# A change to a kernel

A Trainium2 kernel in raw Bass. Each change is traced through the code before it is run; then its result is given, and at the end why.

## The inputs

From the reference program:

~~~python
kernel_name = 'mk_vit_tower_d4_tok_img768_r4_85742b'
~~~

The reference program's inputs, by name, type and shape:

~~~text
x: float32 [64, 64, 64, 3]
L0_tok_W: float32 [768, 192]
L0_tok_b: float32 [192]
L0_tok_pos_emb: float32 [16, 192]
L0_attn_delay_weights: int32 [1, 192]
L0_attn_membrane_potentials: float32 [1, 192]
L0_attn_decay_constant: float32 []
L0_attn_Wq: float32 [192, 192]
L0_attn_Wk: float32 [192, 192]
L0_attn_Wv: float32 [192, 192]
L0_attn_Wo: float32 [192, 192]
L0_attn_bo: float32 [192]
L0_ffn_router_w: float32 [8, 192]
L0_ffn_router_b: float32 [8]
L0_ffn_expert_w: float32 [8, 192, 192]
L0_ffn_expert_b: float32 [8, 192]
L1_attn_Wqkv: float32 [576, 192]
L1_attn_Wproj: float32 [192, 192]
L1_attn_bproj: float32 [192]
L1_attn_s_q: float32 []
L1_attn_s_k: float32 []
L1_attn_s_v: float32 []
L1_attn_s_attn: float32 []
L1_attn_s_after: float32 []
L1_ffn_attn_q: float32 [4, 192, 768]
L1_ffn_attn_k: float32 [4, 192, 768]
L1_ffn_attn_v: float32 [4, 192, 768]
L1_ffn_attn_o: float32 [4, 768, 192]
L1_ffn_ffn_wi: float32 [4, 192, 768]
L1_ffn_ffn_wo: float32 [4, 768, 192]
L1_ffn_ln1: float32 [4, 192]
L1_ffn_ln2: float32 [4, 192]
L1_ffn_ln_f: float32 [192]
L1_ffn_rel_emb: float32 [32, 12]
L1_ffn_gate_w: float32 [2, 192, 8]
L1_ffn_moe_w1: float32 [2, 8, 192, 768]
L1_ffn_moe_w2: float32 [2, 8, 768, 192]
L2_attn_Wq: float32 [192, 192]
L2_attn_bq: float32 [192]
L2_attn_Wk: float32 [192, 192]
L2_attn_bk: float32 [192]
L2_attn_Wv: float32 [192, 192]
L2_attn_bv: float32 [192]
L2_attn_Wo: float32 [192, 192]
L2_attn_bo: float32 [192]
L2_ffn_Wr: float32 [16, 192]
L2_ffn_W1: float32 [16, 192, 768]
L2_ffn_b1: float32 [16, 768]
L2_ffn_W2: float32 [16, 768, 192]
L2_ffn_b2: float32 [16, 192]
L3_attn_wq: float32 [192, 192]
L3_attn_bq: float32 [192]
L3_attn_wk: float32 [192, 192]
L3_attn_bk: float32 [192]
L3_attn_wv: float32 [192, 192]
L3_attn_bv: float32 [192]
L3_attn_wo: float32 [192, 192]
L3_attn_bo: float32 [192]
L3_ffn_router_w: float32 [16, 192]
L3_ffn_w1: float32 [192, 3072]
L3_ffn_w2: float32 [3072, 192]
~~~

## The kernel

This version passes the check below. Parts that the changes do not touch are left out, as marked.

~~~python
from contextlib import ExitStack
import concourse.bass as bass
from concourse import mybir
import numpy as np
ALU = mybir.AluOpType
ACT = mybir.ActivationFunctionType
# ... lines 7 to 12 stand in the diff
TOK = BATCH * SEQ
NT = TOK // P
CH = 96
HALF = 512
PATCH_CHUNKS = 8
FF = 768
FC = FF // P
HEADS = 12
HPU = 3
# ... lines 22 to 27 stand in the diff
def allocate(nc, ctx):
    k = Kern()
    k.nc = nc
    def sb(name, shape, dt=F32):
        return ctx.enter_context(nc.sbuf_tensor(name, shape, dt))
    def sem(name):
        return ctx.enter_context(nc.semaphore(name))
    k.bank = [ctx.enter_context(nc.psum_tensor(f"bank{i}", [P, HALF], F32)) for i in range(8)]
    k.h = sb("h", [P, NT, DIM])
    k.z = sb("z", [P, NT, DIM])
    k.xn = sb("xn", [P, NT, DIM])
# ... lines 39 to 44 left out
    k.lnw = sb("lnw", [CH, 2])
    k.ident = sb("ident", [P, P])
# ... lines 47 to 50 left out
    k.headmask = sb("headmask", [CH, 2, 6])
    k.rope = sb("rope", [CH, 4, SEQ])
    k.before = [sb(f"before{n}", [P, n_e, n_e]) for n, n_e in enumerate((8, 16, 16))]
    k.scal = sb("scal", [P, 8])
    k.feat = sb("feat", [CH, 9, 2])
    k.bias = sb("bias", [P, DIM])
    k.logits = sb("logits", [P, NT, 16])
    k.ex = sb("ex", [P, NT, 16])
    k.cw = sb("cw", [P, NT, 16])
    k.cwT = sb("cwT", [16, TOK])
    k.bout = sb("bout", [16, DIM])
    k.rb = sb("rb", [P, 16])
    k.wr = sb("wr", [CH, 2, 16])
    k.red = sb("red", [P, 4, NT])
# ... lines 65 to 70 stand in the diff
    k.wA = sb("wA", [P, 6 * FF])
# ... lines 72 to 78 stand in the diff
        k.sems.append(s)
# ... lines 80 to 86 stand in the diff
    assert len(k.sem_range) == len(nums)
    return k
def end_phase(k):
    k.nc.all_engine_barrier(sems_to_clear=k.sem_range)
def issue_loads(sp, k, loads):
    for dst, src in loads:
        sp.dma_start(dst, src).then_inc(k.loaded, 16)
    if loads:
        sp.wait_ge(k.loaded, 16 * len(loads))
def chain(eng, sem):
    count = [0]
    def link(ins, n=1):
        count[0] += 1
        ins.then_inc(sem, 1)
        eng.wait_ge(sem, count[0])
    return link
def load_phase(k, loads):
    with k.nc.Block(no_gpsimd_drain=True) as block:
        @block.sync
# ... lines 106 to 112 stand in the diff
            for j in range(HPU):
# ... lines 114 to 119 stand in the diff
    with nc.Block(no_gpsimd_drain=True) as block:
        @block.sync
        def _(sp):
            issue_loads(sp, k, loads)
        @block.tensor
        def _(pe):
            for t in range(NT):
                for c in range(PATCH_CHUNKS):
                    mm = pe.matmul(k.bank[t][:, 0:DIM], patches[:, c, t * P:(t + 1) * P], w[:, c, :],
                                   start=(c == 0), stop=(c == PATCH_CHUNKS - 1))
                mm.then_inc(k.turned, 1)
        @block.vector
        def _(dve):
            link = chain(dve, k.dve_step)
            link(dve.tensor_tensor(pos[:], pos[:], k.bias[:], ALU.add))
            for t in range(NT):
                dve.wait_ge(k.turned, t + 1)
                dve.tensor_tensor(k.h[:, t, :], k.bank[t][:, 0:DIM], pos[:], ALU.add)
    end_phase(k)
def norm_stats(k, dve, link, src, eps, rms):
# ... lines 140 to 146 left out
    if rms:
        link(dve.tensor_tensor(k.var[:], mean, mean, ALU.mult))
        link(dve.tensor_tensor(k.var[:], k.var[:], var, ALU.add))
        dve.tensor_scalar(k.var[:], k.var[:], eps, None, ALU.add).then_inc(k.std_in, 1)
    else:
        dve.tensor_scalar(k.var[:], var, eps, None, ALU.add).then_inc(k.std_in, 1)
    dve.wait_ge(k.std_out, 1)
    link(dve.reciprocal(k.rstd[:], k.std[:]))
def norm_phase(k, src, eps, rms=False, dst=None, loads=()):
# ... lines 156 to 161 left out
    with nc.Block(no_gpsimd_drain=True) as block:
        @block.sync
        def _(sp):
            issue_loads(sp, k, loads)
        @block.scalar
        def _(act):
            act.wait_ge(k.std_in, 1)
            act.activation(k.std[:], k.var[:], ACT.Sqrt).then_inc(k.std_out, 1)
            for n in range(2):
                act.wait_ge(k.turned, 4 * (n + 1))
                if rms:
                    act.activation(out_T(0, n), bank_of(0, n), ACT.Copy, scale=k.lnw[:, 0:1])
                else:
                    act.activation(out_T(0, n), bank_of(0, n), ACT.Copy)
        @block.vector
        def _(dve):
            link = chain(dve, k.dve_step)
            norm_stats(k, dve, link, src, eps, rms)
            for t in range(NT):
                if rms:
                    ins = dve.tensor_scalar(k.xn[:, t, :], src[:, t, :], k.rstd[:, t:t + 1], None, ALU.mult)
                else:
                    ins = dve.tensor_scalar(k.xn[:, t, :], src[:, t, :], k.mv[:, t, 0:1], k.rstd[:, t:t + 1],
                                            ALU.subtract, ALU.mult)
                ins.then_inc(k.normed, 1)
            for n in range(2):
                dve.wait_ge(k.turned, 4 * (n + 1))
# ... lines 189 to 193 left out
        def _(pe):
            for t in range(NT):
                pe.wait_ge(k.normed, t + 1)
                for c in range(2):
                    mm = pe.transpose(k.bank[2 * (t // 4) + c][0:CH, (t % 4) * P:(t % 4 + 1) * P],
                                      k.xn[:, t, c * CH:(c + 1) * CH], k.ident[:])
                mm.then_inc(k.turned, 1)
    end_phase(k)
def final_norm_phase(k, eps):
    with k.nc.Block(no_gpsimd_drain=True) as block:
        @block.scalar
        def _(act):
            act.wait_ge(k.std_in, 1)
            act.activation(k.std[:], k.var[:], ACT.Sqrt).then_inc(k.std_out, 1)
        @block.vector
        def _(dve):
            link = chain(dve, k.dve_step)
            norm_stats(k, dve, link, k.z, eps, True)
            for t in range(NT):
                last = dve.scalar_tensor_tensor(k.xn[:, t, :], k.z[:, t, :], k.rstd[:, t:t + 1], k.bias[:],
                                                ALU.mult, ALU.mult)
            link(last)
            dve.tensor_tensor(k.h[:], k.h[:], k.xn[:], ALU.add)
    end_phase(k)
def attention_phase(k, units, width, dim, units_per_bank, heads_in, score, masks, value, ctx_out, prep=None,
# ... lines 219 to 228 left out
    with nc.Block(no_gpsimd_drain=True) as block:
        @block.sync
        def _(sp):
            issue_loads(sp, k, loads)
        @block.gpsimd
        def _(pool):
            if prep is not None:
                for u in range(units):
                    if u >= 3:
                        pool.wait_ge(k.scores, u - 2)
                    prep(pool, u, kmask[u % 3]).then_inc(k.masked_k, 1)
# ... lines 240 to 272 left out
        def _(act):
            for u in range(units):
                act.wait_ge(k.max_done, u + 1)
                if u >= P_RING:
                    act.wait_ge(k.p_turned, u - P_RING + 1)
                for j in range(width):
                    ins = act.activation(pbuf[u % P_RING][:, j * P:(j + 1) * P], s_bank(u)[:, j * P:(j + 1) * P],
                                         ACT.Exp, bias=k.nmax[:, u, j:j + 1], accum_out=k.rsum[:, u, j:j + 1])
                ins.then_inc(k.exp_done, 1)
        @block.vector
        def _(dve):
            link = chain(dve, k.dve_step)
            for s in range(units + 4):
# ... lines 286 to 296 left out
                if u >= 0 and u % units_per_bank == units_per_bank - 1:
                    b = u // units_per_bank
                    first = b * units_per_bank
# ... lines 300 to 305 left out
def out_projection_phase(k, tiles, chunks, rows, ctx, w, dst, bias, loads=()):
    nc = k.nc
    per_bank = min(chunks, 3)
    nb = chunks // per_bank
    def turn_bank(i, c):
        return k.bank[(i % 2) * nb + c // per_bank][0:rows, (c % per_bank) * P:(c % per_bank + 1) * P]
    with nc.Block(no_gpsimd_drain=True) as block:
        @block.sync
        def _(sp):
            issue_loads(sp, k, loads)
        @block.gpsimd
        def _(pool):
            if bias is not None:
                for t in tiles:
                    pool.tensor_tensor(dst[:, t, :], dst[:, t, :], bias[:], ALU.add).then_inc(k.pool_step, 1)
# ... lines 321 to 350 left out
        def _(dve):
            for i, t in enumerate(tiles):
                if bias is not None:
                    dve.wait_ge(k.pool_step, i + 1)
                dve.wait_ge(k.pv_done, i + 1)
                dve.tensor_tensor(dst[:, t, :], k.bank[4 + i % 2][:, 0:DIM], dst[:, t, :],
                                  ALU.add).then_inc(k.evacuated_v, 1)
# ... lines 358 to 366 left out
def narrow_heads_attention(k, qT, kT, v, maskb, ctx, loads=()):
# ... lines 368 to 379 left out
def rope_projection_phase(k, w, biases, rope, qT, kT, v, loads=()):
# ... lines 381 to 386 left out
    with nc.Block(no_gpsimd_drain=True) as block:
        @block.sync
        def _(sp):
            issue_loads(sp, k, loads)
# ... lines 391 to 422 left out
        def _(pool):
            for i, (which, m, n) in enumerate(jobs):
                pool.wait_ge(k.evacuated_v, 2 * i + 2)
                pool.tensor_tensor((qT, kT)[which][:, m, n * HALF:(n + 1) * HALF], k.tmp[i % 2][0:CH, 0, :],
                                   k.tmp[i % 2][0:CH, 1, :], ALU.add).then_inc(k.pool_step, 1)
    end_phase(k)
def delay_bits_phase(k, delays, mem):
    with k.nc.Block(no_gpsimd_drain=True) as block:
# ... lines 431 to 446 left out
def delay_phase(k, dT, loads):
    steps = (16, 8, 4, 2, 1)
    widths = (31, 23, 19, 17, 16)
    with k.nc.Block(no_gpsimd_drain=True) as block:
        @block.sync
        def _(sp):
            issue_loads(sp, k, loads)
        @block.scalar
        def _(act):
            for i in range(5):
                for c in range(2):
                    if i:
                        act.wait_ge(k.evacuated_v, 2 * (i - 1) + c + 1)
                    act.activation(k.moved[:, c, :, 0:widths[i]],
                                   k.xe[:, c, :, steps[i]:steps[i] + widths[i]], ACT.Copy,
                                   scale=k.bit[:, i, c:c + 1]).then_inc(k.evacuated_a, 1)
        @block.vector
        def _(dve):
            for i in range(5):
                for c in range(2):
                    dve.wait_ge(k.evacuated_a, 2 * i + c + 1)
                    stay = k.xe[:, c, :, 0:widths[i]]
                    out = stay if i < 4 else dT[:, c, :].rearrange("p (b s) -> p b s", s=SEQ)
                    dve.scalar_tensor_tensor(out, stay, k.nbit[:, i, c:c + 1], k.moved[:, c, :, 0:widths[i]],
                                             ALU.mult, ALU.add).then_inc(k.evacuated_v, 1)
    end_phase(k)
def l0_projection_phase(k, w, dT, qT, kT, v):
    jobs = [(which, m, n) for which in range(2) for m in range(2) for n in range(2)]
    with k.nc.Block(no_gpsimd_drain=True) as block:
        @block.tensor
        def _(pe):
            for i, (which, m, n) in enumerate(jobs):
# ... lines 479 to 481 left out
                mm.then_inc(k.turned, 1)
            for t in range(NT):
# ... lines 484 to 487 left out
                mm.then_inc(k.turned, 1)
        @block.scalar
        def _(act):
            for i, (which, m, n) in enumerate(jobs):
                if i == 4:
                    act.wait_ge(k.half_sum, 1)
                act.wait_ge(k.turned, i + 1)
                src = k.bank[i][0:CH, :]
# ... lines 496 to 498 left out
                else:
                    act.activation(kT[:, m, n * HALF:(n + 1) * HALF], src, ACT.Identity, scale=float(DIM ** -0.5),
                                   bias=k.mp[:, m:m + 1]).then_inc(k.evacuated_a, 1)
        @block.vector
        def _(dve):
# ... lines 504 to 510 left out
            dve.tensor_scalar(k.mp[:], k.mp[:], 0.1, None, ALU.mult).then_inc(k.half_sum, 1)
            for i in range(NT // 2):
                dve.wait_ge(k.turned, len(jobs) + 2 * i + 2)
                dve.tensor_copy(v[:, 2 * i:2 * i + 2, :].rearrange("p t d -> p (t d)"), k.bank[i][:, 0:2 * DIM])
    end_phase(k)
def l0_attention(k, qT, kT, v, ctx):
# ... lines 517 to 521 left out
                               kT[:, c, t * P:(t + 1) * P], start=False, stop=(j == 1 and c == 1))
        return mm
    def ctx_out(b, bank, inv):
        return (bank.rearrange("p (t d) -> p t d", t=2), ctx[:, 2 * b:2 * b + 2, :],
                inv.rearrange("p u j -> p (u j)").unsqueeze(2).broadcast_to([P, 2, DIM]))
# ... lines 527 to 533 stand in the diff
    with nc.Block(no_gpsimd_drain=True) as block:
        @block.sync
        def _(sp):
            issue_loads(sp, k, loads)
        @block.tensor
        def _(pe):
            for t in range(NT):
                for c in range(2):
# ... lines 542 to 547 stand in the diff
                    mm = pe.transpose(k.bank[1 + t // 4][0:n_e, (t % 4) * P:(t % 4 + 1) * P], cw[:, t, :],
                                      k.ident[:])
                mm.then_inc(k.turned, 1)
        @block.scalar
        def _(act):
            act.wait_ge(k.std_in, 1)
            act.activation(ex, ex, ACT.Exp).then_inc(k.std_out, 1)
            if want_T:
                act.wait_ge(k.turned, 2)
                for n in range(2):
                    act.activation(k.cwT[0:n_e, n * HALF:(n + 1) * HALF], k.bank[1 + n][0:n_e, :], ACT.Copy)
        @block.vector
        def _(dve):
            link = chain(dve, k.dve_step)
            dve.wait_ge(k.turned, 1)
# ... lines 563 to 574 left out
            a, b = (x[:].rearrange("p (t e f) -> p t e f", t=NT, f=n_e) for x in
                    (k.rank_a[:, 0:NT * n_e * n_e], k.rank_b[:, 0:NT * n_e * n_e]))
            dve.tensor_tensor(a, other, mine, ALU.is_gt)
            link(dve.tensor_tensor(b, other, mine, ALU.is_equal))
# ... lines 579 to 584 stand in the diff
            if norm != "all":
                link(dve.tensor_reduce(k.red[:, 2, :], cw, AX_X, ALU.add))
            if norm == "probs":
                link(dve.scalar_tensor_tensor(k.red[:, 2, :], k.red[:, 1, :], 1e-9, k.red[:, 2, :],
                                              ALU.mult, ALU.add))
            den = k.red[:, 1, :] if norm == "all" else k.red[:, 2, :]
# ... lines 591 to 596 stand in the diff
    with k.nc.Block(no_gpsimd_drain=True) as block:
        @block.sync
        def _(sp):
            issue_loads(sp, k, loads)
        @block.tensor
        def _(pe):
            i = 0
            for t in range(NT):
                for p in range(pairs + 1):
                    if i >= 8:
                        pe.wait_ge(k.evacuated_v, i - 7)
# ... lines 608 to 614 left out
                    mm.then_inc(k.turned, 1)
                    i += 1
        @block.vector
        def _(dve):
            link = chain(dve, k.dve_step)
            i = 0
            for t in range(NT):
                for p in range(pairs + 1):
                    dve.wait_ge(k.turned, i + 1)
                    if p == 0:
                        link(dve.tensor_tensor(k.h[:, t, :], k.bank[i % 8][:, 0:DIM], k.h[:, t, :], ALU.add))
                    else:
                        for s in range(2):
                            e = 2 * (p - 1) + s
                            link(dve.scalar_tensor_tensor(k.h[:, t, :], k.bank[i % 8][:, s * DIM:(s + 1) * DIM],
                                                          k.cw[:, t, e:e + 1], k.h[:, t, :], ALU.mult, ALU.add))
# ... lines 631 to 655 stand in the diff
    units = 2 * slots
    n_g = len(groups)
    per_bank = min(n_g, 2)
    banks = 4 * (n_g // per_bank)
# ... lines 660 to 662 left out
    def first(pe, r, u):
# ... lines 664 to 666 left out
        for m in range(FC):
            g = (r * units + u) * FC + m
            pe.wait_ge(k.hid_step, g + 1)
# ... lines 670 to 672 left out
            mm.then_inc(k.l1_done, 1)
    def second(pe, r, u):
        s = u // 2
        pe.wait_ge(k.hid_step, 4 + (r * units + u + 1) * FC)
        for t in range(4):
            for b in range(n_g // per_bank):
                i = t * (n_g // per_bank) + b
                pe.wait_ge(k.acc_step, start - 4 * per_bank + ((r * units + u) * banks + i + 1) * per_bank)
# ... lines 681 to 686 left out
                mm.then_inc(k.l2_done, 1)
    with nc.Block(no_gpsimd_drain=True) as block:
        @block.sync
        def _(sp):
            for s in range(slots):
                sp.sem_inc(k.w_loaded[s], 16)
            if rounds > 1:
                with sp.Fori(0, rounds - 1) as r:
                    for s in range(slots):
                        sp.wait_ge(k.acc_step, start + (r * units + 2 * (s + 1)) * unit_steps)
                        w1, w2, b1 = expert(2 * r + 2 + s)
                        sp.dma_start(k.w1[s][:], w1).then_inc(k.w_loaded[s], 16)
                        sp.dma_start(k.w2[s][:], w2).then_inc(k.w_loaded[s], 16)
# ... lines 700 to 705 stand in the diff
                first(pe, r, 0)
                for u in range(units):
                    if u + 1 < units:
                        first(pe, r, u + 1)
# ... lines 710 to 716 left out
        def _(act):
            act.sem_inc(k.hid_step, 4)
            def body(r):
                for u in range(units):
                    act.wait_ge(k.acc_step, (r * units + u + 1) * unit_steps)
                    for m in range(FC):
                        act.wait_ge(k.l1_done, (r * units + u) * FC + m + 1)
                        src = k.bank[(u * FC + m) % 4][:]
                        if use_b1:
                            ins = act.activation(k.hT[u % 2][:, m, :], src, func, bias=k.b1[u // 2][:, m:m + 1])
                        else:
                            ins = act.activation(k.hT[u % 2][:, m, :], src, func)
                        ins.then_inc(k.hid_step, 1)
# ... lines 730 to 735 left out
        def _(dve):
            dve.sem_inc(k.acc_step, start)
            def body(r):
                for u in range(units):
                    for t in range(4):
                        tile = 4 * (u % 2) + t
                        for b in range(n_g // per_bank):
                            i = t * (n_g // per_bank) + b
                            dve.wait_ge(k.l2_done, (r * units + u) * banks + i + 1)
                            for j in range(per_bank):
                                step = ((r * units + u) * banks + i) * per_bank + j
                                dve.wait_ge(k.acc_step, start + step - (3 if n_g == 1 else 0))
                                src = k.bank[4 + (u * banks + i) % 4][:, j * DIM:(j + 1) * DIM]
                                out = dst[:, tile, :]
                                if weighted:
                                    col = (slots * r + u // 2) * n_g + b * per_bank + j
                                    ins = dve.scalar_tensor_tensor(out, src, k.cw[:, tile, bass.ds(col, 1)], out,
                                                                   ALU.mult, ALU.add)
                                else:
                                    ins = dve.tensor_tensor(out, src, out, ALU.add)
                                ins.then_inc(k.acc_step, 1)
# ... lines 757 to 762 left out
def quant_projection_phase(k, w, qi, ki, vi, loads=()):
    jobs = [(which, m, n) for which in range(2) for m in range(2) for n in range(2)]
    total = len(jobs) + NT // 2
    def place(i):
# ... lines 767 to 771 left out
    with k.nc.Block(no_gpsimd_drain=True) as block:
        @block.sync
        def _(sp):
            issue_loads(sp, k, loads)
        @block.tensor
        def _(pe):
            for i in range(total):
                if i >= 8:
                    pe.wait_ge(k.evacuated_v, i - 7)
# ... lines 781 to 794 left out
        def _(dve):
            link = chain(dve, k.dve_step)
            link(dve.reciprocal(k.rscal[:], k.scal[:, 0:6]))
            for i in range(total):
                bank, rows, cols, col, _ = place(i)
# ... lines 800 to 809 left out
        def _(pool):
            for i in range(total):
                _, rows, cols, _, dst = place(i)
                pool.wait_ge(k.quant_a, i + 1)
                pool.tensor_scalar(dst, k.tmp[i % 2][0:rows, 1, 0:cols], -ROUND, None, ALU.add).then_inc(k.pool_step, 1)
    end_phase(k)
def quant_attention_phase(k, qi, ki, vi, ctx, loads=()):
    nc = k.nc
    units = 4 * NT
    with nc.Block(no_gpsimd_drain=True) as block:
        @block.sync
        def _(sp):
            issue_loads(sp, k, loads)
        @block.gpsimd
        def _(pool):
            for u in range(units):
                t, g = u // 4, u % 4
                h0 = HPU * (g % 2)
                if u >= 3:
                    pool.wait_ge(k.scores, u - 2)
                q = qi[:, g // 2, t * P:(t + 1) * P].unsqueeze(1).broadcast_to([CH, HPU, P])
                mask = k.headmask[:, 0, h0:h0 + HPU].unsqueeze(2).broadcast_to([CH, HPU, P])
                pool.tensor_tensor(k.kmaskb[u % 3][:], q, mask, ALU.mult).then_inc(k.masked_k, 1)
# ... lines 833 to 856 left out
        def _(act):
            act.wait_ge(k.half_sum, 1)
            for u in range(units):
                act.wait_ge(k.scores, u + 1)
                if u >= 2:
                    act.wait_ge(k.max_done, u - 1)
                act.activation(k.tmp[u % 2][:, 0, 0:HPU * P], k.bank[u % 4][:, 0:HPU * P], ACT.Copy,
                               scale=k.qscale[:, 0:1]).then_inc(k.exp_done, 1)
        @block.vector
        def _(dve):
# ... lines 867 to 875 left out
            def quantise(u):
                a, b = k.tmp[u % 2][:, 0, 0:HPU * P], k.tmp[u % 2][:, 1, 0:HPU * P]
                dve.wait_ge(k.exp_done, u + 1)
                ins = dve.scalar_tensor_tensor(b, a, k.rscal[:, C_SATTN:C_SATTN + 1], blk, ALU.mult, ALU.mult)
# ... lines 880 to 901 left out
def t5_bias_phase(k, bias16, full):
    with k.nc.Block(no_gpsimd_drain=True) as block:
# ... lines 904 to 917 left out
def t5_projection_phase(k, w, qT, kT, v, loads=()):
    jobs = [(which, m, n) for n in range(2) for which in range(2) for m in range(FC)]
    total = len(jobs) + 2 * NT
    with k.nc.Block(no_gpsimd_drain=True) as block:
        @block.sync
        def _(sp):
            issue_loads(sp, k, loads)
        @block.tensor
        def _(pe):
            for i in range(total):
                if i >= 8:
                    pe.wait_ge(k.evacuated_a if i % 2 == 0 else k.evacuated_v, (i - 8) // 2 + 1)
# ... lines 930 to 939 left out
                mm.then_inc(k.turned, 1)
        def evacuate(eng, parity, copy, done):
            for i in range(parity, total, 2):
                eng.wait_ge(k.turned, i + 1)
                if i < len(jobs):
                    which, m, n = jobs[i]
                    ins = copy((qT, kT)[which][:, m, n * HALF:(n + 1) * HALF], k.bank[i % 8][:])
                else:
                    t = (i - len(jobs)) // 2
                    ins = copy(v[:, t, parity * FF // 2:(parity + 1) * FF // 2], k.bank[i % 8][:, 0:FF // 2])
                ins.then_inc(done, 1)
        @block.scalar
        def _(act):
            evacuate(act, 0, lambda o, i: act.activation(o, i, ACT.Copy), k.evacuated_a)
        @block.vector
        def _(dve):
            evacuate(dve, 1, dve.tensor_copy, k.evacuated_v)
    end_phase(k)
def t5_attention(k, qT, kT, v, loads=()):
# ... lines 959 to 968 left out
    def masks(u):
        _, m0, odd = parts(u)
        first = 2 * m0 + odd
# ... lines 972 to 976 left out
    def ctx_out(b, bank, inv):
        t, m0 = b // 2, 3 * (b % 2)
        dst = qT[:, m0:m0 + 3, t * P:(t + 1) * P].rearrange("p m (o d) -> p o m d", o=2)
        return (bank.rearrange("p (o m d) -> p o m d", o=2, m=3), dst,
                inv.unsqueeze(3).broadcast_to([P, 2, 3, 64]))
    attention_phase(k, 4 * NT, HPU, 64, 2, None, score, masks, value, ctx_out, loads=loads)
# ... lines 983 to 992 stand in the diff
            return [(wA6, a[name][:, 0:5]), (woA, a[name][:, 5]), (k.bias[:], a[bias_name])]
        def expert_slots(w1, w2, b1, base=0):
            loads = []
            for s in range(2):
                loads += [(k.w1[s][:], w1(base + s)), (k.w2[s][:], w2(base + s))]
                if b1 is not None:
                    loads.append((k.b1[s][:], b1(base + s)))
            return loads
        with stage() as st:
            patches = tensor(st, "patches", [CH, PATCH_CHUNKS, TOK])
# ... lines 1003 to 1015 stand in the diff
            with stage() as sub:
                k.xe = tensor(sub, "xe", [CH, 2, BATCH, 3 * SEQ])
                k.moved = tensor(sub, "moved", [CH, 2, BATCH, 31])
                k.shift = tensor(sub, "shift", [CH, 2])
# ... lines 1020 to 1072 left out
        with stage() as st:
# ... lines 1074 to 1082 left out
            with nc.Fori(0, 2) as r:
                for j in range(2):
# ... lines 1085 to 1102 left out
                                             wo5, k.z, None)
                    with stage() as sub:
                        k.hT = [tensor(sub, f"t5_hT{j}{i}", [P, FC, HALF]) for i in range(2)]
                        k.rank_a = tensor(sub, f"t5_ra{j}", [P, NT * 64])
# ... lines 1107 to 1119 stand in the diff
            return store(k, out)
        for level in (2, 3):
            with stage() as st:
                qT = tensor(st, f"l{level}_qT", [CH, 2, TOK])
# ... lines 1124 to 1138 left out
            if stop <= 2 * level + 1:
                return store(k, out)
            with stage() as st:
                with stage() as sub:
# ... lines 1143 to 1162 stand in the diff
                return store(k, out)
def t5_start_phase(k):
    with k.nc.Block(no_gpsimd_drain=True) as block:
        @block.vector
        def _(dve):
            dve.tensor_copy(k.z[:], k.xn[:])
    end_phase(k)
def store(k, out):
    with k.nc.Block(no_gpsimd_drain=True) as block:
        @block.sync
        def _(sp):
            sp.dma_start(out, k.h[:]).then_inc(k.stored, 16)
            sp.wait_ge(k.stored, 16)
# ... lines 1176 to 1183 left out
def rows(v):
    v = np.asarray(v).reshape(1, -1)
    return np.repeat(v, P, axis=0)
def columns(v):
    return np.asarray(v).reshape(2, CH).T
def lay_out(i):
# ... lines 1190 to 1192 left out
    a["patches"] = x.transpose(1, 0, 2)
    a["wtok"] = i["L0_tok_W"].reshape(PATCH_CHUNKS, CH, DIM).transpose(1, 0, 2)
    a["pos"] = np.concatenate([i["L0_tok_pos_emb"]] * (P // SEQ), axis=0)
    a["btok"] = rows(i["L0_tok_b"])
# ... lines 1197 to 1202 stand in the diff
    a["headmask"] = np.stack([head, head * np.float32(0.25)], axis=1)
    pos = np.arange(SEQ, dtype=np.float32)
    inv2 = (1.0 / 10000.0 ** (np.arange(0, 16, 2, dtype=np.float32) / 16)).astype(np.float32)
    ang2 = pos[None, :] * inv2[:, None]
# ... lines 1207 to 1267 left out
    w1, w2 = i["L3_ffn_w1"][:, cols], i["L3_ffn_w2"][cols]
# ... lines 1269 to 1283 left out
~~~

## The check

Each version is built for the chip and then run in the instruction-level simulator with its race detector on. The run must end, and the outputs must be finite and agree with the reference within bounds. A version can fail by a data race, a semaphore race, a deadlock, NaN or inf, wrong values, a read of memory that it has not written, or a refusal by the build. The simulator fills memory that was never written with NaN and refuses most reads of bytes that still belong to an earlier tile.

## Change 1, to the kernel above

~~~diff
--- before.py
+++ after.py
@@ -7,6 +7,7 @@
 F32 = mybir.dt.float32
 BF16 = mybir.dt.bfloat16
 I32 = mybir.dt.int32
+U32 = mybir.dt.uint32
 AX_X = mybir.AxisListType.X
 P = 128
 BATCH, SEQ, DIM = 64, 16, 192
@@ -22,6 +23,10 @@
 BIG = 2.0 ** 100
 ROUND = 1.5 * 2.0 ** 23
 S_RING, PT_RING, O_RING, P_RING = 3, 2, 3, 3
+X_SLOTS, W_SLOTS, O_SLOTS = 3, 3, 3
+def blocks_for(n_e):
+    return (2 * TOK + n_e * (P - 1)) // P
+NB_MAX = blocks_for(16)
 C_DECAY, C_SQ, C_SK, C_SV, C_SATTN, C_SAFTER = range(6)
 class Kern:
     pass
@@ -65,6 +70,19 @@
     k.nmax = sb("nmax", [P, 32, HPU])
     k.rsum = sb("rsum", [P, 32, HPU])
     k.rinv = sb("rinv", [P, 32, HPU])
+    k.tri = sb("tri", [P, P], BF16)
+    k.onesb = sb("onesb", [P, P], BF16)
+    k.iota = sb("iota", [P, NB_MAX])
+    k.sel = sb("sel", [P, 2, NT, 16])
+    k.selb = sb("selb", [P, NT * 16], BF16)
+    k.base = sb("base", [P, NT, 16])
+    k.picked = sb("picked", [P, 2, NT, 16])
+    k.plan = sb("plan", [P, 4, 16])
+    k.place = sb("place", [P, 2, NT])
+    k.place_i = sb("place_i", [P, 2, NT], U32)
+    k.gate = sb("gate", [P, 2, NT])
+    k.owner_f = sb("owner_f", [P, NB_MAX])
+    k.owner = sb("owner", [P, NB_MAX], I32)
     k.w1 = [sb(f"w1_{s}", [CH, 2, FF]) for s in range(2)]
     k.w2 = [sb(f"w2_{s}", [P, FC, DIM]) for s in range(2)]
     k.b1 = [sb(f"b1_{s}", [P, FC]) for s in range(2)]
@@ -72,7 +90,11 @@
     names = ("loaded", "dve_step", "pool_step", "normed", "std_in", "std_out", "turned", "evacuated_a",
              "evacuated_v", "scores", "max_done", "exp_done", "p_turned", "pt_copied", "pv_done", "o_copied",
              "masked_k", "l1_done", "hid_step", "l2_done", "acc_step", "w_free0", "w_free1",
-             "w_loaded0", "w_loaded1", "half_sum", "quant_a", "stored")
+             "w_loaded0", "w_loaded1", "half_sum", "quant_a", "stored", "sent", "owner_known",
+             "rows_turned", "rows_copied", "counted", "chosen")
+    names += tuple(f"x_loaded{i}" for i in range(X_SLOTS))
+    names += tuple(f"w1_loaded{i}" for i in range(W_SLOTS)) + tuple(f"w2_loaded{i}" for i in range(W_SLOTS))
+    names += tuple(f"row_in{t}" for t in range(NT)) + tuple(f"back{o}" for o in range(O_SLOTS))
     k.sems = []
     for n in names:
         s = sem(n)
@@ -80,7 +102,11 @@
     (k.loaded, k.dve_step, k.pool_step, k.normed, k.std_in, k.std_out, k.turned, k.evacuated_a,
      k.evacuated_v, k.scores, k.max_done, k.exp_done, k.p_turned, k.pt_copied, k.pv_done, k.o_copied,
      k.masked_k, k.l1_done, k.hid_step, k.l2_done, k.acc_step, w_free0, w_free1,
-     w_loaded0, w_loaded1, k.half_sum, k.quant_a, k.stored) = k.sems
+     w_loaded0, w_loaded1, k.half_sum, k.quant_a, k.stored, k.sent, k.owner_known,
+     k.rows_turned, k.rows_copied, k.counted, k.chosen, *rest) = k.sems
+    k.x_loaded, rest = rest[:X_SLOTS], rest[X_SLOTS:]
+    k.w1_loaded, k.w2_loaded, rest = rest[:W_SLOTS], rest[W_SLOTS:2 * W_SLOTS], rest[2 * W_SLOTS:]
+    k.row_in, k.back = rest[:NT], rest[NT:]
     k.w_free, k.w_loaded = [w_free0, w_free1], [w_loaded0, w_loaded1]
     nums = [s.num for s in k.sems]
     k.sem_range = range(min(nums), max(nums) + 1)
@@ -106,7 +132,7 @@
         def _(sp):
             issue_loads(sp, k, loads)
     end_phase(k)
-def masks_phase(k, causal01):
+def masks_phase(k, causal01, tri01, zero):
     with k.nc.Block(no_gpsimd_drain=True) as block:
         @block.vector
         def _(dve):
@@ -114,6 +140,15 @@
                 dve.tensor_scalar(k.maskb[:, j, :], k.blk[:, j, :], -1.0, BIG, ALU.add, ALU.mult)
                 dve.tensor_scalar(k.causalb[:, j, :], causal01[:], -1.0, BIG, ALU.add, ALU.mult)
             dve.tensor_copy(k.identb[:], k.ident[:])
+            dve.tensor_copy(k.tri[:], tri01[:])
+            dve.memset(k.onesb[:], 1.0)
+            dve.memset(zero[:], 0.0).then_inc(k.dve_step, 1)
+        @block.sync
+        def _(sp):
+            sp.wait_ge(k.dve_step, 1)
+            sp.dma_start(k.rows_in.rearrange("(b p) d -> p b d", p=P),
+                         zero[:].unsqueeze(1).broadcast_to([P, NB_MAX, DIM])).then_inc(k.stored, 16)
+            sp.wait_ge(k.stored, 16)
     end_phase(k)
 def embed_phase(k, patches, w, pos, loads):
     nc = k.nc
@@ -527,7 +562,7 @@
     attention_phase(k, NT // 2, 2, DIM, 1, None, score,
                     lambda u: [k.maskb[:, 0:2, :].rearrange("p j q -> p (j q)")],
                     lambda u, j: v[:, 2 * u + j, :], ctx_out)
-def router_phase(k, n_e, top, norm, before, has_bias, want_T, loads=()):
+def router_phase(k, n_e, top, norm, before, has_bias, want_T, loads=(), sparse=False):
     nc = k.nc
     lg, ex = k.logits[:, :, 0:n_e], k.ex[:, :, 0:n_e]
     cw = k.cw[:, :, 0:n_e]
@@ -542,6 +577,17 @@
                     mm = pe.matmul(k.bank[0][:, t * n_e:(t + 1) * n_e], k.xT[:, c, t * P:(t + 1) * P],
                                    k.wr[:, c, 0:n_e], start=(c == 0), stop=(c == 1))
             mm.then_inc(k.turned, 1)
+            if sparse:
+                pe.wait_ge(k.chosen, 1)
+                for t in range(NT):
+                    mm = pe.matmul(k.bank[4][:, 0:n_e], k.onesb[:], k.selb[:, t * n_e:(t + 1) * n_e],
+                                   start=(t == 0), stop=(t == NT - 1))
+                mm.then_inc(k.counted, 1)
+                width = NT * n_e
+                for s in range(NT):
+                    mm = pe.matmul(k.bank[3][:, s * n_e:width], (k.onesb if s else k.tri)[:],
+                                   k.selb[:, 0:width - s * n_e], start=(s == 0), stop=(s == NT - 1))
+                mm.then_inc(k.counted, 1)
             if want_T:
                 pe.wait_ge(k.normed, 1)
                 for t in range(NT):
@@ -579,6 +625,12 @@
             link(dve.tensor_tensor(b, b, earlier, ALU.mult))
             link(dve.tensor_tensor(a, a, b, ALU.add))
             link(dve.tensor_reduce(cw, a, AX_X, ALU.add))
+            if sparse:
+                dve.tensor_scalar(k.selb[:, 0:NT * n_e].rearrange("p (t e) -> p t e", e=n_e), cw, float(top), None,
+                                  ALU.is_lt).then_inc(k.chosen, 1)
+                for c in range(2):
+                    link(dve.tensor_scalar(k.sel[:, c, :, 0:n_e], cw, float(c), None, ALU.is_equal))
+                plan_blocks(k, dve, link, n_e, before)
             dve.wait_ge(k.std_out, 1)
             link(dve.tensor_reduce(k.red[:, 1, :], ex, AX_X, ALU.add))
             link(dve.scalar_tensor_tensor(cw, cw, float(top), ex, ALU.is_lt, ALU.mult))
@@ -591,6 +643,178 @@
             link(dve.reciprocal(k.red[:, 3, :], den))
             dve.tensor_tensor(cw, cw, k.red[:, 3, :].unsqueeze(2).broadcast_to([P, NT, n_e]),
                               ALU.mult).then_inc(k.normed, 1)
+            if sparse:
+                dve.wait_ge(k.normed, 1)
+                for c in range(2):
+                    link(dve.tensor_tensor(k.picked[:, c, :, 0:n_e], k.sel[:, c, :, 0:n_e], cw, ALU.mult))
+                    link(dve.tensor_reduce(k.gate[:, c, :], k.picked[:, c, :, 0:n_e], AX_X, ALU.add))
+    end_phase(k)
+def plan_blocks(k, dve, link, n_e, before):
+    nb = blocks_for(n_e)
+    used, first, end = (k.plan[:, i, 0:n_e] for i in range(3))
+    dve.wait_ge(k.counted, 1)
+    link(dve.tensor_scalar(used, k.bank[4][:, 0:n_e], 1.0 / P, (P - 1.0) / (2 * P), ALU.mult, ALU.add))
+    link(dve.tensor_scalar(used, used, ROUND, None, ALU.add))
+    link(dve.tensor_scalar(used, used, -ROUND, None, ALU.add))
+    square = k.rank_a[:, 0:n_e * n_e].rearrange("p (e f) -> p e f", f=n_e)
+    link(dve.tensor_tensor(square, used.unsqueeze(1).broadcast_to([P, n_e, n_e]), before[:], ALU.mult))
+    link(dve.tensor_reduce(first, square, AX_X, ALU.add))
+    dve.wait_ge(k.counted, 2)
+    base = k.base[:, :, 0:n_e]
+    link(dve.scalar_tensor_tensor(base, first.unsqueeze(1).broadcast_to([P, NT, n_e]), float(P),
+                                  k.bank[3][:, 0:NT * n_e].rearrange("p (t e) -> p t e", e=n_e), ALU.mult, ALU.add))
+    for c in range(2):
+        link(dve.tensor_tensor(k.picked[:, c, :, 0:n_e], k.sel[:, c, :, 0:n_e], base, ALU.mult))
+        link(dve.tensor_reduce(k.place[:, c, :], k.picked[:, c, :, 0:n_e], AX_X, ALU.add))
+    link(dve.tensor_copy(k.place_i[:], k.place[:]))
+    link(dve.tensor_tensor(end, first, used, ALU.add))
+    passed = k.rank_b[:, 0:nb * n_e].rearrange("p (b e) -> p b e", e=n_e)
+    link(dve.tensor_tensor(passed, end.unsqueeze(1).broadcast_to([P, nb, n_e]),
+                           k.iota[:, 0:nb].unsqueeze(2).broadcast_to([P, nb, n_e]), ALU.is_le))
+    link(dve.tensor_reduce(k.owner_f[:, 0:nb], passed, AX_X, ALU.add))
+    link(dve.tensor_scalar(k.owner[:, 0:nb], k.owner_f[:, 0:nb], float(n_e - 1), None, ALU.min))
+def send_rows(pool, k):
+    for c in range(2):
+        for t in range(NT):
+            pool.indirect_dma_start(k.rows_in, bass.IndirectOffsetOnAxis(ap=k.place_i[:, c, t:t + 1], axis=0),
+                                    k.xn[:, t, :], None).then_inc(k.sent, 16)
+    pool.wait_ge(k.sent, 16 * 2 * NT)
+def expert_blocks_phase(k, n_e, func, dst, expert, use_b1=False, send=False, bias=False):
+    nc = k.nc
+    nb = blocks_for(n_e)
+    extra = 1 if send else 0
+    with nc.Block(no_gpsimd_drain=True) as block:
+        @block.sync
+        def _(sp):
+            for b in range(nb):
+                s, x = b % W_SLOTS, b % X_SLOTS
+                e = sp.value_load(k.owner[0:1, b:b + 1], min_val=0, max_val=n_e - 1)
+                w1, w2, b1 = expert(e)
+                if b >= W_SLOTS:
+                    sp.wait_ge(k.l1_done, 2 * (b - W_SLOTS + 1))
+                    if use_b1:
+                        sp.wait_ge(k.hid_step, b - W_SLOTS + 1)
+                sp.dma_start(k.ew1[s][:], w1).then_inc(k.w1_loaded[s], 16)
+                if use_b1:
+                    sp.dma_start(k.eb1[s][:], b1).then_inc(k.w1_loaded[s], 16)
+                if send and b == 0:
+                    sp.wait_ge(k.owner_known, 1)
+                if b >= X_SLOTS:
+                    sp.wait_ge(k.rows_turned, b - X_SLOTS + 1)
+                sp.dma_start(k.xg[x][:], k.rows_in[b * P:(b + 1) * P, :]).then_inc(k.x_loaded[x], 16)
+                if b >= W_SLOTS:
+                    sp.wait_ge(k.l2_done, b - W_SLOTS + 1)
+                sp.dma_start(k.ew2[s][:], w2).then_inc(k.w2_loaded[s], 16)
+        @block.gpsimd
+        def _(pool):
+            if send:
+                send_rows(pool, k)
+                pool.sem_inc(k.owner_known, 1)
+            for b in range(nb):
+                pool.wait_ge(k.evacuated_v, b + 1)
+                pool.dma_start(k.rows_out[b * P:(b + 1) * P, :], k.og[b % O_SLOTS][:]).then_inc(k.back[b % O_SLOTS], 16)
+            for o in range(O_SLOTS):
+                pool.wait_ge(k.back[o], 16 * len(range(o, nb, O_SLOTS)))
+            for t in range(NT):
+                for c in range(2):
+                    pool.indirect_dma_start(k.gg[:, t, c, :], None, k.rows_out[0:nb * P, :],
+                                            bass.IndirectOffsetOnAxis(ap=k.place_i[:, c, t:t + 1], axis=0)
+                                            ).then_inc(k.row_in[t], 16)
+        @block.tensor
+        def _(pe):
+            def turn(b):
+                pe.wait_ge(k.x_loaded[b % X_SLOTS], 16 * (b // X_SLOTS + 1))
+                if b >= 2:
+                    pe.wait_ge(k.rows_copied, b - 1)
+                for c in range(2):
+                    mm = pe.transpose(k.bank[b % 2][0:CH, c * P:(c + 1) * P],
+                                      k.xg[b % X_SLOTS][:, c * CH:(c + 1) * CH], k.ident[:])
+                mm.then_inc(k.rows_turned, 1)
+            def first(b):
+                s = b % W_SLOTS
+                pe.wait_ge(k.rows_copied, b + 1)
+                pe.wait_ge(k.w1_loaded[s], (32 if use_b1 else 16) * (b // W_SLOTS + 1))
+                if b >= 2:
+                    pe.wait_ge(k.hid_step, b - 1)
+                for m in range(FC):
+                    for c in range(2):
+                        mm = pe.matmul(k.bank[2 + 2 * (b % 2) + m // 4][:, (m % 4) * P:(m % 4 + 1) * P],
+                                       k.ew1[s][:, c, m * P:(m + 1) * P], k.xgT[b % 2][:, c, :],
+                                       start=(c == 0), stop=(c == 1))
+                    if m in (3, FC - 1):
+                        mm.then_inc(k.l1_done, 1)
+            def second(b):
+                s = b % W_SLOTS
+                pe.wait_ge(k.hid_step, b + 1)
+                pe.wait_ge(k.w2_loaded[s], 16 * (b // W_SLOTS + 1))
+                if b >= 2:
+                    pe.wait_ge(k.evacuated_v, b - 1)
+                for m in range(FC):
+                    mm = pe.matmul(k.bank[6 + b % 2][:, 0:DIM], k.hg[b % 2][:, m, :], k.ew2[s][:, m, :],
+                                   start=(m == 0), stop=(m == FC - 1))
+                mm.then_inc(k.l2_done, 1)
+            if bias:
+                for t in range(NT):
+                    if t >= 2:
+                        pe.wait_ge(k.acc_step, t - 1)
+                    pe.matmul(k.bank[6 + t % 2][:, 0:DIM], k.cwT[0:n_e, t * P:(t + 1) * P], k.bout[0:n_e, :],
+                              start=True, stop=True).then_inc(k.turned, 1)
+                pe.wait_ge(k.acc_step, NT)
+            turn(0)
+            for b in range(nb + 1):
+                if b < nb:
+                    first(b)
+                if b + 1 < nb:
+                    turn(b + 1)
+                if b >= 1:
+                    second(b - 1)
+        @block.scalar
+        def _(act):
+            for b in range(nb):
+                src = [k.bank[2 + 2 * (b % 2) + i] for i in range(2)]
+                act.wait_ge(k.l1_done, 2 * b + 1)
+                if b >= 2:
+                    act.wait_ge(k.l2_done, b - 1)
+                if use_b1:
+                    for m in range(FC):
+                        if m == 4:
+                            act.wait_ge(k.l1_done, 2 * b + 2)
+                        ins = act.activation(k.hg[b % 2][:, m, :], src[m // 4][:, (m % 4) * P:(m % 4 + 1) * P], func,
+                                             bias=k.eb1[b % W_SLOTS][:, m:m + 1])
+                else:
+                    act.activation(k.hg[b % 2][:, 0:4, :].rearrange("p m q -> p (m q)"), src[0][:], func)
+                    act.wait_ge(k.l1_done, 2 * b + 2)
+                    ins = act.activation(k.hg[b % 2][:, 4:FC, :].rearrange("p m q -> p (m q)"), src[1][:, 0:2 * P], func)
+                ins.then_inc(k.hid_step, 1)
+        @block.vector
+        def _(dve):
+            link = chain(dve, k.dve_step)
+            if bias:
+                link(dve.tensor_tensor(dst[:], dst[:], k.xn[:], ALU.add))
+                for t in range(NT):
+                    dve.wait_ge(k.turned, t + 1)
+                    dve.tensor_tensor(dst[:, t, :], k.bank[6 + t % 2][:, 0:DIM], dst[:, t, :],
+                                      ALU.add).then_inc(k.acc_step, 1)
+            for b in range(nb + 1):
+                if b < nb:
+                    dve.wait_ge(k.rows_turned, b + 1)
+                    if b >= 2:
+                        dve.wait_ge(k.l1_done, 2 * (b - 1))
+                    dve.tensor_copy(k.xgT[b % 2][:].rearrange("p c q -> p (c q)"),
+                                    k.bank[b % 2][0:CH, 0:2 * P]).then_inc(k.rows_copied, 1)
+                if b >= 1:
+                    o = b - 1
+                    dve.wait_ge(k.l2_done, o + 1)
+                    if o >= O_SLOTS:
+                        dve.wait_ge(k.back[o % O_SLOTS], 16 * (o // O_SLOTS))
+                    dve.tensor_copy(k.og[o % O_SLOTS][:], k.bank[6 + o % 2][:, 0:DIM]).then_inc(k.evacuated_v, 1)
+            if bias:
+                dve.wait_ge(k.acc_step, NT)
+            for t in range(NT):
+                dve.wait_ge(k.row_in[t], 32)
+                for c in range(2):
+                    link(dve.scalar_tensor_tensor(dst[:, t, :], k.gg[:, t, c, :], k.gate[:, c, t:t + 1], dst[:, t, :],
+                                                  ALU.mult, ALU.add))
     end_phase(k)
 def linear_experts_phase(k, w, n_e, loads=()):
     pairs = n_e // 2
@@ -631,25 +855,8 @@
                     dve.sem_inc(k.evacuated_v, 1)
                     i += 1
     end_phase(k)
-def bias_experts_phase(k, n_e, add_xn, loads=()):
-    with k.nc.Block(no_gpsimd_drain=True) as block:
-        @block.sync
-        def _(sp):
-            issue_loads(sp, k, loads)
-        @block.tensor
-        def _(pe):
-            for t in range(NT):
-                pe.matmul(k.bank[t][:, 0:DIM], k.cwT[0:n_e, t * P:(t + 1) * P], k.bout[0:n_e, :],
-                          start=True, stop=True).then_inc(k.turned, 1)
-        @block.vector
-        def _(dve):
-            link = chain(dve, k.dve_step)
-            link(dve.tensor_tensor(k.h[:], k.h[:], k.xn[:], ALU.add))
-            for t in range(NT):
-                dve.wait_ge(k.turned, t + 1)
-                dve.tensor_tensor(k.h[:, t, :], k.bank[t][:, 0:DIM], k.h[:, t, :], ALU.add)
-    end_phase(k)
-def hidden_phase(k, n_e, func, dst, expert, groups=((0, 1, 2, 3, 4, 5),), weighted=True, use_b1=False, loads=()):
+def hidden_phase(k, n_e, func, dst, expert, groups=((0, 1, 2, 3, 4, 5),), weighted=True, use_b1=False, loads=(),
+                 send=False):
     nc = k.nc
     slots = min(2, n_e)
     rounds = n_e // slots
@@ -700,6 +907,10 @@
                         if use_b1:
                             sp.dma_start(k.b1[s][:], b1).then_inc(k.w_loaded[s], 16)
             issue_loads(sp, k, loads)
+        @block.gpsimd
+        def _(pool):
+            if send:
+                send_rows(pool, k)
         @block.tensor
         def _(pe):
             def body(r):
@@ -983,10 +1194,21 @@
 def build(nc, a, out, stop=99):
     with ExitStack() as ctx:
         k = allocate(nc, ctx)
+        k.rows_in = nc.dram_tensor("rows_in", (NB_MAX * P, DIM), F32, kind="Internal").ap()
+        k.rows_out = nc.dram_tensor("rows_out", (NB_MAX * P, DIM), F32, kind="Internal").ap()
         def stage():
             return ExitStack()
         def tensor(stack, name, shape, dt=F32):
             return stack.enter_context(nc.sbuf_tensor(name, shape, dt))
+        def block_buffers(stack, name):
+            k.xg = [tensor(stack, f"{name}_xg{i}", [P, DIM]) for i in range(X_SLOTS)]
+            k.xgT = [tensor(stack, f"{name}_xgT{i}", [CH, 2, P]) for i in range(2)]
+            k.hg = [tensor(stack, f"{name}_hg{i}", [P, FC, P]) for i in range(2)]
+            k.og = [tensor(stack, f"{name}_og{i}", [P, DIM]) for i in range(O_SLOTS)]
+            k.gg = tensor(stack, f"{name}_gg", [P, NT, 2, DIM])
+            k.ew1 = [tensor(stack, f"{name}_ew1{i}", [CH, 2, FF]) for i in range(W_SLOTS)]
+            k.ew2 = [tensor(stack, f"{name}_ew2{i}", [P, FC, DIM]) for i in range(W_SLOTS)]
+            k.eb1 = [tensor(stack, f"{name}_eb1{i}", [P, FC]) for i in range(W_SLOTS)]
         wA6 = k.wA[0:CH, 0:5 * 2 * DIM].rearrange("p (w c n) -> p w c n", w=5, c=2)
         woA = k.wA[0:CH, 5 * 2 * DIM:6 * 2 * DIM].rearrange("p (c n) -> p c n", c=2)
         def attention_loads(name, bias_name):
@@ -1003,13 +1225,15 @@
             wtok = tensor(st, "wtok", [CH, PATCH_CHUNKS, DIM])
             pos = tensor(st, "pos", [P, DIM])
             causal01 = tensor(st, "causal01", [P, P])
+            tri01 = tensor(st, "tri01", [P, P])
+            zero = tensor(st, "zero", [P, DIM])
             load_phase(k, [(patches[:], a["patches"]), (wtok[:], a["wtok"]), (pos[:], a["pos"]),
                            (k.bias[:], a["btok"]), (k.ident[:], a["ident"]), (k.blk[:], a["blk"]),
-                           (causal01[:], a["causal"]), (k.headmask[:], a["headmask"]), (k.rope[:], a["rope"]),
+                           (causal01[:], a["causal"]), (tri01[:], a["tri"]), (k.iota[:], a["iota"]), (k.headmask[:], a["headmask"]), (k.rope[:], a["rope"]),
                            (k.before[0][:], a["before8"]), (k.before[1][:], a["before16"]),
                            (k.before[2][:], a["before16p"]), (k.scal[:], a["scal"]), (k.feat[:], a["feat"]),
                            (k.wr[:, :, 0:8], a["l0_wr"]), (k.rb[:, 0:8], a["l0_rb"])])
-            masks_phase(k, causal01)
+            masks_phase(k, causal01, tri01, zero)
             embed_phase(k, patches, wtok, pos, [(wA6[:, 0:3], a["l0_w"][:, 0:3]), (woA, a["l0_w"][:, 3])])
         with stage() as st:
             dT = tensor(st, "dT", [CH, 2, TOK])
@@ -1107,13 +1331,14 @@
                         k.rank_b = tensor(sub, f"t5_rb{j}", [P, NT * 64])
                         norm_phase(k, k.z, 1e-6, rms=True,
                                    loads=[(k.wr[:, :, 0:8], a["t5_gate"][r])] if j == 1 else [])
-                        hidden_phase(k, 1, ACT.Relu, k.z, None, weighted=False)
                         if j == 1:
-                            router_phase(k, 8, 2, "top", k.before[0], False, False,
-                                         loads=expert_slots(lambda e: a["t5_moe1"][r * 8 + e],
-                                                            lambda e: a["t5_moe2"][r * 8 + e], None))
-                            hidden_phase(k, 8, ACT.Gelu, k.z,
-                                         lambda e: (a["t5_moe1"][r * 8 + e], a["t5_moe2"][r * 8 + e], None))
+                            router_phase(k, 8, 2, "top", k.before[0], False, False, sparse=True)
+                        hidden_phase(k, 1, ACT.Relu, k.z, None, weighted=False, send=(j == 1))
+                    if j == 1:
+                        with stage() as sub:
+                            block_buffers(sub, f"t5_{j}")
+                            expert_blocks_phase(k, 8, ACT.Gelu, k.z,
+                                                lambda e: (a["t5_moe1"][r * 8 + e], a["t5_moe2"][r * 8 + e], None))
             load_phase(k, [(k.bias[:], a["t5_lnf"])])
             final_norm_phase(k, 1e-6)
         if stop <= 4:
@@ -1143,20 +1368,18 @@
                     k.rank_a = tensor(sub, f"rank_a{level}", [P, NT * 256])
                     k.rank_b = tensor(sub, f"rank_b{level}", [P, NT * 256])
                     if level == 2:
-                        norm_phase(k, k.h, 1e-5,
-                                   loads=expert_slots(lambda e: a["l2_w1"][e], lambda e: a["l2_w2"][e],
-                                                      lambda e: a["l2_b1"][e]))
-                        router_phase(k, 16, 2, "all", k.before[1], False, True)
+                        norm_phase(k, k.h, 1e-5)
+                        router_phase(k, 16, 2, "all", k.before[1], False, True, sparse=True)
                     else:
                         norm_phase(k, k.h, 1e-5,
                                    loads=expert_slots(lambda e: a["l3_w1"][e], lambda e: a["l3_w2"][e], None))
                         router_phase(k, 16, 8, "top", k.before[2], False, False)
-                k.hT = [tensor(st, f"l{level}_hT{i}", [P, FC, HALF]) for i in range(2)]
                 if level == 2:
-                    bias_experts_phase(k, 16, True)
-                    hidden_phase(k, 16, ACT.Gelu, k.h, lambda e: (a["l2_w1"][e], a["l2_w2"][e], a["l2_b1"][e]),
-                                 use_b1=True)
+                    block_buffers(st, "l2")
+                    expert_blocks_phase(k, 16, ACT.Gelu, k.h, lambda e: (a["l2_w1"][e], a["l2_w2"][e], a["l2_b1"][e]),
+                                        use_b1=True, send=True, bias=True)
                 else:
+                    k.hT = [tensor(st, f"l{level}_hT{i}", [P, FC, HALF]) for i in range(2)]
                     hidden_phase(k, 4, ACT.Gelu_apprx_tanh, k.h, lambda e: (a["l3_w1"][e], a["l3_w2"][e], None),
                                  groups=((0,), (1,), (2, 3), (4, 5)))
             if level == 3 or stop <= 2 * level + 2:
@@ -1197,6 +1420,8 @@
     n = np.arange(P)
     same = (n[:, None] // SEQ == n[None, :] // SEQ)
     a["ident"] = np.eye(P, dtype=np.float32)
+    a["tri"] = (n[:, None] < n[None, :]).astype(np.float32)
+    a["iota"] = rows(np.arange(NB_MAX, dtype=np.float32))
     a["blk"] = np.repeat(same.astype(np.float32)[:, None, :], HPU, axis=1)
     a["causal"] = (same & (n[None, :] <= n[:, None])).astype(np.float32)
     head = (np.arange(CH)[:, None] // 16 == np.arange(6)[None, :]).astype(np.float32)
~~~

### Trace

1. The diff, in order.
- Constants: `U32`, three ring sizes, `NB_MAX = blocks_for(16)`.
- `allocate`: `tri`, `onesb`, `selb` (BF16), `sel`, `base`, `picked`, `plan`, `place`, `place_i`, `gate`, `owner` and more, plus 26 semaphores.
- `masks_phase`: fills `tri` and `onesb`, and zeroes DRAM `rows_in`.
- `router_phase`: `sparse` adds matmuls into banks 4 and 3, `plan_blocks` and `gate`.
- `send_rows`: scatters `xn` to `rows_in`.
- `expert_blocks_phase`: new, all eight banks, rings of 3 and 2.
- `bias_experts_phase` removed; `hidden_phase` gains a Pool part.
- `build`: `block_buffers`; T5 runs the router before the dense FFN; level 2 goes sparse.
- `lay_out`: `tri`, `iota`.

2. Sizes. TOK = 1024 and NT = 8. `blocks_for(8)` = 3064 // 128 = 23; `blocks_for(16)` = 4080 // 128 = 31. The sum of ceilings cannot exceed either. The semaphore names come to 28+6+3+6+8+3 = 54, and the unpacking takes 34, 3, 6, then 8 and 3. That agrees.

3. Are the padding rows initialised? `memset(zero[:], 0.0).then_inc(k.dve_step, 1)` precedes SP's `wait_ge(k.dve_step, 1)`, and the DMA covers 31 blocks before `wait_ge(k.stored, 16)`. Later padding rows hold zeros or old finite rows. No NaN arises there.

4. Router matmuls. Bank 4 receives ones^T times `selb`, summed over 8 tiles: counts on every partition. Bank 3 at s=0 takes `tri` over 128 columns, a count of earlier tokens in each tile. At s=1 `onesb` adds columns 0:width-n_e into n_e:width, so tile t gains tile t-1; at s=7 tile 7 gains tile 0. Only s=0 has `start`, so its bit clearing harms no open group, and bank 4 is a separate bank. DVE reads bank 4 after `counted` 1 while PE writes bank 3, and reads bank 3 after 2. No bank collision.

5. Planning arithmetic. For counts 0, 1, 128, 129, the value c/128 + 127/256 is 0.496, 0.504, 1.496, 1.504; rounding gives 0, 1, 1, 2, a correct ceiling. `before` masks earlier experts, as the tie-break named `earlier` does. `base` is 128·first plus the prefix, with a single PSUM input. `place` selects rank 0 or 1, and two ranks of one token lie in different experts, so scatter rows are distinct. `owner` counts ends at or below b, capped at n_e-1. `rank_b` needs 23·8 = 184 of 512 and 31·16 = 496 of 2048. Each dependent step is linked.

6. Does overwriting `cw` race with the `chosen` instruction? `dve.wait_ge(k.counted, 1)` follows PE's wait on `chosen`, so that read has completed. `gate` starts after `wait_ge(k.normed, 1)`. The orders PE chosen→counted→normed and DVE chosen→counted→normed do not cross.

7. Block pipeline, first trips. PE runs turn(0), first(0), turn(1), first(1), turn(2), second(0), first(2), turn(3), second(1). SP at b=3 needs `l1_done` 2, `rows_turned` 1 and `l2_done` 1, and at level 2 also `hid_step` 1; all come before PE needs x block 3. DVE at b copies block b, then evacuates b-1; second(b-1) follows first(b) and turn(b+1), whose wait is `rows_copied` ≥ b. A middle trip, b=10: the x load of 10 sits behind `l2_done` ≥ 7, second(6), while turn(10) comes just after first(9). The last trip nb skips first and turn and runs second(nb-1). No cycle.

8. Rings and banks. `xgT[b%2]` is rewritten after `l1_done` 2(b-1), that is first(b-2). `hg[b%2]` waits `l2_done` b-1. Banks 0/1 are protected by `rows_copied`, 2–5 by `hid_step`, 6/7 by `evacuated_v`. ACT reads the first hidden bank at `l1_done` 2b+1 while PE writes the second. In that bank each m closes c=0 and c=1 before the next `start`, so cleared bits hurt nothing. `og` waits `back` 16·(o//3). All close.

9. Semaphores with several DMAs. `w1_loaded` takes 32 per trip in level 2 and the wait is the full 32·(b//3+1); the next DMA of that slot follows `l1_done`, which follows that wait. `row_in[t]` waits 32 for two gathers, `sent` the total 256. The Trainium skill says only the full count means that data landed; these waits take it.

10. Bias part at level 2. Banks 6 and 7 are reused at t=2 after `acc_step` 1, and PE waits `acc_step` 8 before blocks. DVE and the scatter both read `xn`. DVE waits 8 before combining into `dst`. Closed. Where `bout` is loaded is left out.

11. Space. `block_buffers` adds 2304+2048+6144+2304+12288+18432+13824+72 = 57416 bytes. It replaces 24576 of `hT` at level 2 and runs after T5's `hT` and rank tensors are released. The totals cannot be formed from the printed lines.

12. Are the rows sent the same data that the experts formerly read? The old T5 expert call used `hidden_phase` on the transposed norm output, `xT` as in the router's `k.xT[:, c, ...]`. In `norm_phase` with `rms=True`, DVE writes `k.xn[:, t, :]` as `src * k.rstd` only. The norm weight enters afterwards, on the way out of PSUM: `act.activation(out_T(0, n), bank_of(0, n), ACT.Copy, scale=k.lnw[:, 0:1])`. So `xn` is unweighted and `xT` is weighted.

13. Does anything restore the weight in the new path? `send_rows` scatters `k.xn[:, t, :]`. The gathered rows go through `pe.transpose(... k.xg ..., k.ident[:])`, and DVE does a plain `tensor_copy(k.xgT[...], k.bank[b % 2][0:CH, 0:2 * P])`. No `lnw` appears. `t5_moe1` reaches `ew1` by plain DMA and the diff changes no `t5_moe1` layout. The experts of T5 therefore get z·rstd without the norm weight, while router and dense FFN still read the weighted `xT`.

14. Level 2 by contrast uses `rms=False`: the printed ACT copy has no scale, and `xn` already holds (src - mean)·rstd. There `xn` and `xT` agree, so the same path is sound.

15. Does the T5 gap show? It vanishes only where the weights are ones; how `lnw` is drawn and loaded is left out. The kernel treats it as data, per channel, and so does `final_norm_phase` with `t5_lnf`. With general weights the expert outputs are finite but wrong, and `z` carries them into `h`.

16. Remaining doubts: 16 scatters unordered among themselves, with distinct rows, and up to 31 `value_load` results. Neither is decided as a fault by a printed line. Synchronisation closes throughout. The first forecast failure is wrong values from the T5 experts' missing norm weight, subject to `lnw` not being all ones.

Verdict before the run: it gives wrong values (chance of passing: 38 in 100).

### Result

The version failed with a semaphore race.

~~~text
SemaphoreRace: Pool (I-6804) drains, which waits for semaphore $128 sent to reach 512, the software DGE's count for the DMAs it queued on it, but the semaphore is at 256 after being decremented or cleared without a dma_reset: on hardware Pool is still waiting (dma_reset the semaphore before clearing it).
~~~

## Trying a fix

Pool's drain I-6804 expects $128 `sent` at 512 and finds 256. `send_rows` queues 2·NT = 16 scatters of 16 each, so one call adds 256. `end_phase` then clears `k.sem_range`, but the software DGE keeps its 256. The second pass of `nc.Fori(0, 2)` raises that record to 512 while the cleared semaphore reaches only 256. The change set this off by issuing `indirect_dma_start` on Pool with a semaphore that every phase clears. `back` (128, 128, 112 per T5 call) and `row_in` (32) have the same slip. A repair needs a `dma_reset` after all those DMAs have landed and before the clear. DVE alone waits for `row_in`, so `end_phase`, behind a barrier, is the safe common place; a flag limits it to phases with Pool DMAs.

~~~diff
--- before.py
+++ after.py
@@ -96,4 +96,5 @@
     names += tuple(f"w1_loaded{i}" for i in range(W_SLOTS)) + tuple(f"w2_loaded{i}" for i in range(W_SLOTS))
     names += tuple(f"row_in{t}" for t in range(NT)) + tuple(f"back{o}" for o in range(O_SLOTS))
+    k.pool_dmas = False
     k.sems = []
     for n in names:
@@ -114,4 +115,8 @@
     return k
 def end_phase(k):
+    if k.pool_dmas:
+        k.nc.all_engine_barrier()
+        k.nc.gpsimd.dma_reset(k.sem_range)
+        k.pool_dmas = False
     k.nc.all_engine_barrier(sems_to_clear=k.sem_range)
 def issue_loads(sp, k, loads):
@@ -680,8 +685,9 @@
                                     k.xn[:, t, :], None).then_inc(k.sent, 16)
     pool.wait_ge(k.sent, 16 * 2 * NT)
+    k.pool_dmas = True
 def expert_blocks_phase(k, n_e, func, dst, expert, use_b1=False, send=False, bias=False):
     nc = k.nc
     nb = blocks_for(n_e)
-    extra = 1 if send else 0
+    k.pool_dmas = True
     with nc.Block(no_gpsimd_drain=True) as block:
         @block.sync
~~~

The first barrier follows every wait on `sent`, `back` and `row_in`, so the reset meets no DMA in flight and the clear follows it; the second pass again expects 256. The risks are that `dma_reset` may not take the range that `sems_to_clear` takes, and that the missing T5 norm weight of steps 12 and 13 may now show as wrong values unless `lnw` is all ones. Passing is a little more likely than not. Chance of passing: 57 in 100.

The patched version gave wrong values.

~~~text
output 0 (64, 16, 192): relative error 1.190e-01 (under 2e-2 is asked for); farthest at (16, 8, 55): 9.66574764251709 for -1.6052582263946533
~~~

### A second try, on top of the first

The first try's fault is gone: the run now ends and no semaphore error remains. What it hid shows, a relative error of 0.119 where under 0.02 is asked for; its likely source is the slip of steps 12 and 13. With `rms=True`, `k.xn` holds only `src * k.rstd`, and `k.lnw` is applied on the way from bank to `xT`. The change sends `xn` instead, and the plain `tensor_copy` into `xgT` leaves the weight out, so T5's experts see unweighted rows. The repair must multiply channel chunk c by `k.lnw[:, c:c + 1]`. After the transpose channels lie on partitions, so that copy can apply it and `xn` stays as it is. Level 2 uses the norm without `rms` and needs no weight.

~~~diff
--- before.py
+++ after.py
@@ -686,5 +686,5 @@
     pool.wait_ge(k.sent, 16 * 2 * NT)
     k.pool_dmas = True
-def expert_blocks_phase(k, n_e, func, dst, expert, use_b1=False, send=False, bias=False):
+def expert_blocks_phase(k, n_e, func, dst, expert, use_b1=False, send=False, bias=False, rms=False):
     nc = k.nc
     nb = blocks_for(n_e)
@@ -807,6 +807,12 @@
                     if b >= 2:
                         dve.wait_ge(k.l1_done, 2 * (b - 1))
-                    dve.tensor_copy(k.xgT[b % 2][:].rearrange("p c q -> p (c q)"),
-                                    k.bank[b % 2][0:CH, 0:2 * P]).then_inc(k.rows_copied, 1)
+                    if rms:
+                        for c in range(2):
+                            ins = dve.tensor_scalar(k.xgT[b % 2][:, c, :], k.bank[b % 2][0:CH, c * P:(c + 1) * P],
+                                                    k.lnw[:, c:c + 1], None, ALU.mult)
+                    else:
+                        ins = dve.tensor_copy(k.xgT[b % 2][:].rearrange("p c q -> p (c q)"),
+                                              k.bank[b % 2][0:CH, 0:2 * P])
+                    ins.then_inc(k.rows_copied, 1)
                 if b >= 1:
                     o = b - 1
@@ -1345,5 +1351,6 @@
                             block_buffers(sub, f"t5_{j}")
                             expert_blocks_phase(k, 8, ACT.Gelu, k.z,
-                                                lambda e: (a["t5_moe1"][r * 8 + e], a["t5_moe2"][r * 8 + e], None))
+                                                lambda e: (a["t5_moe1"][r * 8 + e], a["t5_moe2"][r * 8 + e], None),
+                                                rms=True)
             load_phase(k, [(k.bias[:], a["t5_lnf"])])
             final_norm_phase(k, 1e-6)
~~~

T5's experts again receive z·rstd·`lnw`, the values that `xT` gives the router and the dense layer. `rows_copied` still rises once per block, on the second of two in-order DVE instructions, and no space is added. No printed load replaces `lnw` between the norm and the expert blocks. What remains is a left-out load of `lnw`, or another wrong value that the printed lines do not show; planning, gates and rings recount correctly. Chance of passing: 83 in 100.

The patched version passed the check.

The runs confirm both parts: the first patch removed the semaphore race, and the second, the `lnw` product, removed the wrong values. The patched version was not run on a chip. It cures both faults and keeps the sparse path. The first patch adds a barrier and a `dma_reset` at the end of each phase that sets the flag. The resets for `sent` and for `back` and `row_in` were not tested separately.

## Why change 1 failed

The deciding rule comes from the message: a clear does not reset the count that the software DGE keeps, so a `dma_reset` must come before it. Before the change the printed DMAs were issued from `sp`, and no printed Pool DMA stood in the range that the barrier clears. By the message, a chip's Pool would still be waiting; the runs show the simulator alone.

The second fault has its own rule: a path that takes `xn` in place of `xT` has to apply whatever was applied between the two.

The trace in hindsight. Step 9's "`sent` the total 256" is true of one call, and the patched version keeps that wait, but the step stopped there. The false claim is step 16's "Synchronisation closes throughout", and with it the forecast that wrong values would be the first failure. No step followed `sent` through `end_phase` into a second call, although the printed code shows both: `sems_to_clear=k.sem_range`, and `send_rows` reached inside `nc.Fori(0, 2)` and again at level 2. The reset rule itself had to be known.

Steps 12 and 13 named a real second fault, which the race hid. The first try's run gave wrong values, and the run with `lnw` on the copy into `xgT` passed, so the doubt of step 15 is settled. Step 4's 128 columns are the width at level 2; at T5 `NT * n_e` is 64, which changes nothing in its argument.

To carry over. When a change queues DMAs from Pool on a semaphore that is later decremented or cleared, carry the software DGE's count past that point to Pool's later drains. By this message, a `dma_reset` must come before the clear; placing it after the waits for the DMAs to land is what the patched version does, behind a barrier.
